# A change to a kernel

A Trainium2 kernel in raw Bass. Each change is traced through the code before it is run; then its result is given, and at the end why.

## The inputs

From the reference program:

~~~python
kernel_name = 'mk_gnn_ffn_d1_gnn_r8_8d9202'
~~~

The reference program's inputs, by name, type and shape:

~~~text
x: float32 [6250, 256]
src: int32 [206250]
dst: int32 [206250]
L0_gnn_W: float32 [256, 256]
L0_gnn_b: float32 [256]
L0_gnn_prelu_a: float32 [256]
L0_ffn_Wr: float32 [256, 8]
L0_ffn_br: float32 [8]
L0_ffn_W1: float32 [8, 256, 512]
L0_ffn_b1: float32 [8, 512]
L0_ffn_W2: float32 [8, 512, 256]
L0_ffn_b2: float32 [8, 256]
L0_ffn_gamma: float32 [256]
L0_ffn_beta: float32 [256]
~~~

## The kernel

This version passes the check below. Parts that the changes do not touch are left out, as marked.

~~~python
import itertools
from contextlib import ExitStack
import concourse.bass as bass
from concourse import mybir
ALU = mybir.AluOpType
ACT = mybir.ActivationFunctionType
AXX = mybir.AxisListType.X
F32 = mybir.dt.float32
F32R = mybir.dt.float32r
BF16 = mybir.dt.bfloat16
I32 = mybir.dt.int32
U32 = mybir.dt.uint32
ds = bass.ds
P = 128
# ... lines 15 to 17 left out
GN = 8
GROUPS = P // GN
CPG = 3
WINDOWS = ((0, 3), (2, 6), (5, 8))
CUTS = (0, 2, 3, 5, 6, 8)
ROWS = GROUPS * CPG
STEPS = 4
# ... lines 25 to 30 stand in the diff
U = 9
# ... lines 32 to 38 stand in the diff
    return -(-(-(-E // P)) // RANGE) * RANGE
def padded_edges(E):
    return P * edge_columns(E) + max(P * U, P * GCH, edge_columns(E))
def gnn_ffn_kernel(nc, a, out, E):
    x, src, dst, pairs = a["x"], a["src"], a["dst"], a["pairs"]
    N, D = out.shape
    NX, _, F = a["W1"].shape
    T = -(-N // P)
    REST = N - (T - 1) * P
    KD, KF = D // P, F // P
    COLS = edge_columns(E)
    EDGES = P * COLS
    KEYS = GN * T
    GROUP_BITS = GROUPS.bit_length() - 1
    NCUT = len(CUTS)
    assert GROUPS == 1 << GROUP_BITS and NCUT * T <= 512
    MID = KEYS // 2
# ... lines 56 to 61 left out
    NRANGE = COLS // RANGE
    BATCH = P * U
    MAXB = -(-EDGES // BATCH) + 1
    BIG = float(EDGES)
    CAP = float(-(-N * CAPACITY_FACTOR // NX))
    GT = 3
    NG = (T - 1) // GT
    HELD, FIRST, SQUARED, FIX_FROM, EARLY = 24, 12, 22, 22, 16
# ... lines 70 to 76 stand in the diff
    WARM = (12, 12, 2)
    CF = TOP_K * KF
    GF = 4
    GATHERED = sorted(d for first in GFIRST for d in range(first, T - 3, GCYCLE))
# ... lines 81 to 90 stand in the diff
            hi = DENSE.index(d + 1) + 1
            q, n = (i - lo) * STEPS + s, (hi - lo) * STEPS - 1
# ... lines 93 to 97 left out
        m, lo, hi = items(i, s)
# ... lines 99 to 105 left out
    x1_dram = nc.dram_tensor("x1_dram", (T * P, D), F32, kind="Internal").ap()
    h_table = nc.dram_tensor("h_table", (T * P, 2 * D), F32, kind="Internal").ap()
    with ExitStack() as ctx:
        def sb(name, shape, dt=F32):
            return ctx.enter_context(nc.sbuf_tensor(name, shape, dt))
# ... lines 111 to 113 left out
        ident = sb("ident", [P, P])
        ident_r = sb("ident_r", [P, P], F32R)
# ... lines 116 to 124 stand in the diff
        bias_bc = sb("bias_bc", [P, D])
# ... lines 126 to 159 stand in the diff
        mean = sb("mean", [P, T])
        sd = sb("sd", [P, T])
# ... lines 162 to 165 left out
        xin = sb("xin", [P, 2, D])
        x1 = sb("x1", [P, 2, D])
# ... lines 168 to 185 left out
        def tenants(at, end=REGION_END):
            place_at = [at]
            def take(name, shape, dt=F32):
# ... lines 189 to 193 left out
                assert place_at[0] <= end
                return t
            return take
        room = tenants(RING_AT, TAB_AT)
        row = room("row", [P, RING, 2 * D], F32R)
        hot_row = room("hot_row", [P, RING, P], F32R)
# ... lines 200 to 212 stand in the diff
        xmv = room("xmv", [P, T, 2])
        room = tenants(RING_AT, TAB_AT)
# ... lines 215 to 217 left out
        room = tenants(ADJ_AT)
        adj = [room(f"adj{k}", [P, P * T], F32R) for k in range(2)]
        xs = tenants(ADJ_AT)("xs", [P, T, D])
        y_tab = tenants(TAB_AT)("y_tab", [P, HELD, 2 * D])
        room = tenants(TAB_AT + EARLY * 2 * D * WORD, ADJ_AT)
# ... lines 223 to 240 left out
        room = tenants(ADJ_AT)
# ... lines 242 to 256 left out
        room = tenants(TAB_AT)
# ... lines 258 to 274 left out
        bank_pairs = [ctx.enter_context(nc.psum_tensor(f"banks{i}", [P, 2, 512], F32)) for i in range(4)]
        banks = [bank_pairs[i // 2][:, i % 2, :] for i in range(8)]
        h_ps, turn_ps, deg = banks[0:2], banks[2:4], banks[4]
        cum_ps, off_ps, flag_ps = banks[5], banks[6], banks[7]
# ... lines 279 to 285 stand in the diff
        held = sem("held")
        consts = sem("consts")
# ... lines 288 to 310 left out
        total_kept = sem("total_kept")
# ... lines 312 to 323 left out
        cum_made = sem("cum_made")
        off_made = sem("off_made")
        flag_made = sem("flag_made")
# ... lines 327 to 336 left out
        tile_by_sp = [sem(f"tile_by_sp{k}") for k in range(2)]
        x1_by_sp = [sem(f"x1_by_sp{k}") for k in range(2)]
        raw_in = [sem(f"raw_in{k}") for k in range(2)]
        raw_free = sem("raw_free")
        decoded = sem("decoded")
        edges_turned = sem("edges_turned")
        turned_kept = sem("turned_kept")
        hot_ready = sem("hot_ready")
        bank_ready = sem("bank_ready")
        bank_kept = sem("bank_kept")
        loop_added = sem("loop_added")
# ... lines 348 to 351 left out
        tile_in = [sem(f"tile_in{k}") for k in range(2)]
        x1_stored = [sem(f"x1_stored{k}") for k in range(2)]
# ... lines 354 to 394 left out
        done = sem("done")
# ... lines 396 to 402 stand in the diff
        NORM = 5
# ... lines 404 to 408 left out
        def hold(eng, semaphore, value):
            eng.wait_ge(semaphore, value)
# ... lines 411 to 419 stand in the diff
            return buf[:, ds(t, 1), :].rearrange("p o d -> p (o d)")
# ... lines 421 to 450 left out
        def _(sp):
# ... lines 452 to 460 left out
            for buf, name in ((bias_bc, "b"), (slope_bc, "prelu_a")):
                sp.dma_start(buf[:, :], a[name].rearrange("(o n) -> o n", o=1).to_broadcast([P, D])).then_inc(weights_in, 16)
            def load_late():
                sp.dma_start(b1_rows[:, :], a["b1"].rearrange("e (k p) -> (e k) p", p=P)).then_inc(late_in, 16)
# ... lines 465 to 487 stand in the diff
                        m = GATHERED.index(d)
                        sp.wait_ge(row_used, (m + 1) * GCH)
                        load_list(m + 2)
                    if d == GATHERED[-1]:
                        sp.wait_ge(row_used, NGATH * GCH)
                        load_late()
                for d in (T - 2, T - 1):
                    landed, value = x1_landed(d)
                    sp.wait_ge(landed, value)
                sp.sem_inc(x1_out, T)
            with sp.Else():
# ... lines 499 to 503 left out
                with sp.Fori(0, T) as d:
                    start, n, first = block_edges(sp, d)
                    with sp.Fori(0, n) as j:
                        b = first + j
                        at = nc.s_assert_within(start + j * BATCH, 0, EDGES, skip_runtime_bounds_check_because="a block's last batch starts before its last edge")
# ... lines 509 to 537 left out
        def _(pool):
# ... lines 539 to 541 left out
            for buf, value in ((ident[:, :], 0.0), (eps[:, :], LN_EPS), (ones[:, :], 1.0), (W[:, :, 0:1], -1.0 / (D * ROOT))):
                g.memset(buf, value).then_inc(first_consts, 1)
            pool.wait_ge(first_consts, N_FIRST - 1)
            g.affine_select(out=ident[:, :], in_=ident[:, :], compare_op=ALU.not_equal, fill=1.0, base=0,
                            pattern=[[-1, P]], channel_multiplier=1).then_inc(first_consts, 1)
            g.iota(position[:, :], [[0, SEGS], [1, SEG]], base=1, channel_multiplier=0, allow_small_or_imprecise_dtypes=True).then_inc(position_made, 1)
# ... lines 548 to 568 stand in the diff
            g.memset(zacc[:, :], 0.0).then_inc(zacc_clear, 1)
            pool.wait_ge(zacc_clear, 1)
            def store_x1(d, k):
                hold(pool, epi, d * EPI + (2 * EPI + 5))
                g.dma_start(x1_dram[ds(d * P, P), :], x1[:, k, :]).then_inc(x1_stored[k], 16)
            def finish_x1(k, stored):
                hold(pool, x1_stored[k], stored)
                pool.sem_inc(x1_out, 1)
            def load_x1():
                for k in range(2):
# ... lines 579 to 596 stand in the diff
                        pool.wait_ge(h_kept, 16 * len(TABLE_PARTS))
# ... lines 598 to 601 left out
                    g.indirect_dma_start(
                        out=row[:, u, :].bitcast(F32), out_offset=None, in_=h_table,
# ... lines 604 to 635 stand in the diff
                for d in (2 * GT - 2, 2 * GT - 1):
                    landed, value = x1_landed(d)
                    pool.wait_ge(landed, value)
                load_x1()
            with pool.Else():
                tab_made(pool)
                for buf, pattern, m in ((gpos, [[RANGE, NRANGE]], COLS), (block_node, [[P, T]], 0), (batch_starts, [[BATCH, MAXB]], 0)):
# ... lines 643 to 645 left out
                def gathers(d):
                    load_tile(d, 0)
                    _, n, first = block_edges(pool, d)
                    with pool.Fori(0, n) as j:
                        b = first + j
                        for h, (lo, hi) in enumerate(PARTS):
                            pool.wait_ge(src_in[h], (b + 1) * 16)
                            for u in range(lo, hi):
                                hold(pool, slot_free, b * U + (u + 1))
                                g.indirect_dma_start(
                                    out=rows[:, u, :], out_offset=None, in_=h_table,
                                    in_offset=bass.IndirectOffsetOnAxis(ap=src_ix[h][:, u - lo:u - lo + 1], axis=0),
# ... lines 658 to 690 left out
        def _(dve):
            v = nc.vector
            pro = [0]
            def step(ins):
                pro[0] += 1
                ins.then_inc(dve_pro, 1)
# ... lines 697 to 788 left out
                    degree_step(i * 2 + 1, 1)
# ... lines 790 to 796 stand in the diff
            for j in range(CPG):
                step(v.tensor_scalar(row_is[:, j:j + 1], row_j[:, :], float(j), None, ALU.is_equal))
            dve.wait_ge(deg_ready, 1)
            step(v.tensor_copy(deg_sb[:, :], deg[:, 0:T]))
            settled()
            v.tensor_scalar(deg_loop[:, :], deg_sb[:, :], 1.0, None, ALU.add).then_inc(deg_kept, 1)
            def root_of(lo, hi):
                v.scalar_tensor_tensor(out=scale[:, lo:hi], in0=xmv[:, lo:hi, 1], scalar=LN_EPS, in1=deg_loop[:, lo:hi],
                                       op0=ALU.add, op1=ALU.mult).then_inc(root_in, 1)
            dve.wait_ge(deg_kept, 1)
            dve.wait_ge(square_made, FIRST)
# ... lines 808 to 826 stand in the diff
            settled()
            step(v.tensor_tensor(width[:, 2, :], cut[:, 5, :], later[:, 1, :], ALU.subtract))
            settled()
            v.tensor_scalar(width[:, :, :], width[:, :, :], float(P), None, ALU.is_gt, ALU.add, accum_out=lost[:, :]).then_inc(lost_made, 1)
            v.tensor_scalar(wide_block[:, :], wide_block[:, :], float(P * GCH), None, ALU.is_gt, ALU.add, accum_out=over_wide[:, :]).then_inc(lost_made, 1)
            step(v.tensor_scalar(pick[:, 0, :], cut[:, 0, :], row_is[:, 0:1], None, ALU.mult))
            settled()
            step(v.scalar_tensor_tensor(out=pick[:, 1, :], in0=later[:, 0, :], scalar=row_is[:, 1:2], in1=pick[:, 0, :], op0=ALU.mult, op1=ALU.add))
# ... lines 835 to 841 stand in the diff
            x_stats(dve_tiles[at + 7:at + 9])
            dve.wait_ge(flag_made, 1)
            v.tensor_copy(flag[:, :], flag_ps[0:1, 0:1]).then_inc(flag_ready, 1)
            x_stats(dve_tiles[at + 9:])
# ... lines 846 to 888 left out
            def x1_stats(d, k, alone):
# ... lines 890 to 894 left out
                else:
                    landed, value = tile_landed(d)
                    dve.wait_ge(landed, value)
                    if d >= 2:
                        landed, value = x1_landed(d - 2)
# ... lines 900 to 906 left out
            def x1_norm(d, k, n=P):
# ... lines 908 to 911 left out
                v.scalar_tensor_tensor(out=zacc[0:n, :], in0=x1[0:n, k, :], scalar=rstd[0:n, ds(d, 1)], in1=zacc[0:n, :],
                                       op0=ALU.mult, op1=ALU.add).then_inc(zsum_done, 1)
            def shifts(lo, hi, means):
                dve.wait_ge(epi, (hi + 2) * EPI)
                v.scalar_tensor_tensor(out=shift[:, lo:hi], in0=means, scalar=-1.0, in1=rstd[:, lo:hi], op0=ALU.mult, op1=ALU.mult).then_inc(shift_ready, 1)
            def shift_total():
# ... lines 918 to 954 stand in the diff
                        if lo == 0 and hi:
# ... lines 956 to 958 left out
                            v.tensor_scalar(own_dst[:, :], lists[:, m % 2, :, 1], -1.0, float(P * GATHERED[m]), ALU.mult, ALU.add).then_inc(own_dst_made, 1)
                def rows_of(b):
# ... lines 961 to 981 stand in the diff
                    if b > 1:
                        x1_stats(d, d % 2, 0)
                among = pro[0]
                last_scales(lambda: decode(0))
                dve.wait_ge(key_made, 1)
# ... lines 987 to 996 stand in the diff
                    rows_of(b)
# ... lines 998 to 1003 stand in the diff
                x1_sum(T - 1, acc[LAST])
# ... lines 1005 to 1008 left out
            with dve.Else():
# ... lines 1010 to 1019 left out
                shape = [P, T, NRANGE]
# ... lines 1021 to 1219 left out
        def _(act):
# ... lines 1221 to 1272 left out
            def last_tiles(between):
                for t in range(SPLIT, T):
                    tile_step(t, between.get(t))
            def deviation(d):
                act.wait_ge(epi, d * EPI + (2 * EPI + 7))
# ... lines 1278 to 1286 stand in the diff
                        at = (s_ * SG + 2 * j) * GN
                        s.copy(adj[k][:, :].rearrange("p (q n) -> p q n", n=P)[:, :, at:at + 2 * GN].rearrange("p q (b n) -> p q b n", b=2),
                               bank_pairs[j][:, :, 0:KEYS].rearrange("p b (n q) -> p q b n", q=T)).then_inc(bank_kept, 2)
                def keep_first(i):
                    act.wait_ge(bank_ready, i + 1 + 2 * SG)
                    s.copy(adj[0][:, :].rearrange("p (q n) -> p q n", n=P)[:, :, i * GN:(i + 1) * GN],
                           first_ps[i % 3][:, 0:KEYS].rearrange("p (n q) -> p q n", q=T)).then_inc(bank_kept, 1)
                def hot_rows(i, s_):
# ... lines 1295 to 1302 left out
                    if made:
                        act.wait_ge(squared, made[-1] + 1)
                        first, n = made[0] % RING, len(made)
                        for lo, hi in ((first, min(first + n, RING)), (0, max(first + n - RING, 0))):
                            if hi > lo:
                                hot = hot_row[:, lo:hi, :].rearrange("p u n -> p (u n)")
                                s.activation(hot, hot.bitcast(F32), ACT.Relu, scale=-1.0, bias=ones[:, 0:1]).then_inc(hot_row_made, hi - lo)
                def counts(b):
                    k = b % 2
                    d = DENSE[b - 2]
                    beside = b > 2 and d - 1 in GATHERED
                    if b > 2:
# ... lines 1315 to 1329 stand in the diff
                deviation(T - 2)
                act.wait_ge(epi, (T - 1) * EPI + (2 * EPI + 7))
# ... lines 1332 to 1393 left out
        def _(pe):
# ... lines 1395 to 1438 left out
            with pe.If(by_runs(pe)):
                for c in range(RSTEPS):
                    k = c % 2
                    pe.wait_ge(ones_ready, c * 2 + 2)
                    for q in range(SC):
                        last = mm(deg[:, 0:T], hot_src[:, k, :, q], hot_run[k][:, q // PAIR, :, q % PAIR],
# ... lines 1445 to 1449 left out
            with pe.Else():
                pe.wait_ge(consts, N_CONSTS)
                mm(deg[:, 0:T], zero[:, :], zero[:, 0:T], start=True, stop=True)
                def count(c, k):
                    pe.wait_ge(ones_ready, c * 2 + 2)
                    for q in range(SC):
                        last = mm(deg[:, 0:T], hot_src[:, k, :, q], hot_blk[k][:, :, q], start=False, stop=True, skip_group_check=True)
# ... lines 1457 to 1462 left out
            pe.sem_inc(deg_ready, 1)
# ... lines 1464 to 1481 stand in the diff
                pe.wait_ge(rt, 1)
                for q in range(KD):
                    last = mm(rt_ps[0:1, 0:NX], zmean[:, q:q + 1], Wr[:, q, :], start=(q == 0), stop=(q == KD - 1))
                last.then_inc(rt_pe, 1)
            def zacc_sums():
                mm(zsum[:, 0:KD], ones[:, :], shift_sum[:, :].to_broadcast([P, KD]), start=True, stop=True, skip_group_check=True)
                for q in range(KD):
                    mm(zsum[:, q:q + 1], zacc[:, q * P:(q + 1) * P], ones[:, 0:1], start=False, stop=True, skip_group_check=True)
            def last_shift():
                pe.wait_ge(shift_ready, 3)
                mm(zsum[:, 0:KD], ones[0:REST, :], shift[0:REST, T - 1:T].to_broadcast([REST, KD]), start=False, stop=True, skip_group_check=True).then_inc(zsum_ready, 1)
            def stay_warm(n):
                for _ in range(n):
# ... lines 1495 to 1506 stand in the diff
                    pe.wait_ge(hot_ready, b * ((1 + CPG) * STEPS) + (1 + CPG) * (s + 1))
                    for g in range(SG):
                        pe.wait_ge(bank_kept, b * (STEPS * SG) + (s * SG + g + 1))
                        for j, (lo, hi) in enumerate(WIN):
                            last = mm(adj_ps[g][:, lo:hi], hot_src[:, kk, :, j * SG + g], hot_win[kk][j][:, g // PAIR, :, g % PAIR],
                                      start=(j == 0), stop=True, skip_group_check=True)
                        last.then_inc(bank_ready, 1)
                def count_first(i):
# ... lines 1515 to 1518 left out
                    for j, (lo, hi) in enumerate(WIN):
                        last = mm(first_ps[i % 3][:, lo:hi], hot_src[:, s % 2, :, j * SG + g], hot_win[s % 2][j][:, g // PAIR, :, g % PAIR],
                                  start=(j == 0), stop=True, skip_group_check=True)
                    last.then_inc(bank_ready, 1)
                def add_rows(i, lo, hi):
                    k, d = i % 2, DENSE[i]
                    order_of = [q for q in range(T) if q != d] + [d]
                    for at in range(lo, hi):
# ... lines 1527 to 1529 left out
                        last = mm(acc[k][:, :], adj[k][:, q * P:(q + 1) * P], tab[:, q, :], start=(at == 0), stop=(at == T - 1), skip_group_check=True)
# ... lines 1531 to 1533 left out
                def add_gathered(i, s):
                    m, lo, hi = items(i, s)
                    for j in range(lo, hi):
# ... lines 1537 to 1541 left out
                        if j < GCH:
                            pe.wait_ge(hot_row_made, n + 1)
                            pe.wait_ge(row_in[n % RING], n // RING * 16 + 16)
                            mm(acc_row[:, :], hot_row[:, n % RING, :], row[:, n % RING, :], start=(j == 0), stop=False, skip_group_check=True).then_inc(row_used, 1)
                        else:
                            mm(acc_row[:, :], ident_r[:, :], tab[:, GATHERED[m], :], start=False, stop=True, skip_group_check=True).then_inc(acc_ready, 1)
                def window(i):
# ... lines 1549 to 1556 stand in the diff
                                sums_free(pe, DENSE[i - 2])
                        add_gathered(i, s)
                        add_rows(i, cuts[s], cuts[s + 1])
# ... lines 1560 to 1572 stand in the diff
                    window(i)
# ... lines 1574 to 1583 left out
            with pe.Else():
# ... lines 1585 to 1588 left out
                for k in range(2):
                    last = nc.tensor.transpose(lim_ps[k][0:T, 0:P], lim[:, k, :], ident[:, :])
# ... lines 1591 to 1699 left out
~~~

## The check

Each version is built for the chip and then run in the instruction-level simulator with its race detector on. The run must end, and the outputs must be finite and agree with the reference within bounds. A version can fail by a data race, a semaphore race, a deadlock, NaN or inf, wrong values, a read of memory that it has not written, or a refusal by the build. The simulator fills memory that was never written with NaN and refuses most reads of bytes that still belong to an earlier tile.

## Change 1, to the kernel above

~~~diff
--- before.py
+++ after.py
@@ -25,6 +25,8 @@
 SG = GROUPS // STEPS
 SC = SG * CPG
 PAIR = 2
+HALF = 64
+BOTH = HALF + ROWS
 SEGS = 12
 SLOTS = 8
 USED = 7
@@ -32,7 +34,7 @@
 PARTS = ((0, 3), (3, 6), (6, 9))
 RANGE = 48
 GCH = 35
-GFIRST, GCYCLE = (5, 9), 9
+GFIRST, GCYCLE = (5,), 4
 RING = 9
 def edge_columns(E):
     assert RANGE % (2 * SC) == 0
@@ -70,7 +72,7 @@
     FIX_ENDS = [min(HELD, max(0, t + 1 - FIX_FROM)) for t in range(T)]
     ROOT_AT, KEY_AT = 13, 7
     SPLIT = HELD + 3
-    HOT_AT, COUNT_AT, NEXT_AT = SPLIT + 1, SPLIT + 6, SPLIT + 18
+    HOT_AT, COUNT_AT = SPLIT + 1, SPLIT + 6
     assert COUNT_AT + GROUPS == T
     assert FIX_ENDS[-1] == HELD and FIX_ENDS[HELD - 1] < FIRST
     ROOT = float(D) ** 0.5
@@ -81,10 +83,27 @@
     FROM = 2
     DENSE = [d for d in range(T) if d not in GATHERED]
     ND, NGATH, ITEMS = len(DENSE), len(GATHERED), GCH + 1
-    BY_SP = 4
+    NP = (ND + 1) // 2
+    def even_runs(cols):
+        at = 0
+        while at < len(cols):
+            n = 1
+            while at + n < len(cols) and cols[at + n] - cols[at + n - 1] == cols[min(at + 1, len(cols) - 1)] - cols[at]:
+                n += 1
+            yield at, n, cols[at], cols[at + 1] - cols[at] if n > 1 else 1
+            at += n
+    def picks(cols, every):
+        for r in range(every):
+            for at, n, col, step in even_runs(cols[r::every]):
+                first = r + at * every
+                yield slice(first, first + (n - 1) * every + 1, every), slice(col, col + (n - 1) * step + 1, step)
+    HALVES = [(h * HALF, h * HALF + ROWS, list(picks(DENSE[h::2], GCYCLE - 1))) for h in range(2)]
+    LISTED = list(picks(GATHERED, 1))
+    N_KEYS = sum(len(cols) for _, _, cols in HALVES)
+    N_STARTS = N_KEYS + len(LISTED)
     TABLE_PARTS = ((0, 8), (HELD, 32), (8, 16), (32, 40), (16, HELD), (40, T))
     LAST = (ND - 1) % 2
-    assert DENSE[ND - 3:] == [T - 3, T - 2, T - 1] and BY_SP % 2 == 0 and DENSE[FROM + 2] + 1 >= BY_SP <= GATHERED[0] and NGATH % 2 == 0
+    assert DENSE[ND - 3:] == [T - 3, T - 2, T - 1] and NGATH % len(GFIRST) == 0 and ROWS <= HALF
     def items(i, s):
         lo = FROM
         for m, d in enumerate(GATHERED):
@@ -116,9 +135,8 @@
         iota = sb("iota", [P, P])
         iota_src = sb("iota_src", [P, P, SC], BF16)
         iota_key = sb("iota_key", [P, KEYS, PAIR], BF16)
-        order = sb("order", [ROWS, ROWS], BF16)
+        order = sb("order", [BOTH, BOTH], BF16)
         ones = sb("ones", [P, P])
-        zero = sb("zero", [P, P])
         dinv = sb("dinv", [P, T])
         eps = sb("eps", [P, 1])
         neg_half = sb("neg_half", [P, 1])
@@ -126,34 +144,34 @@
         slope_bc = sb("slope_bc", [P, D])
         Wr = sb("Wr", [P, KD, NX])
         br = sb("br", [1, NX])
-        block_key = sb("block_key", [ROWS, T])
-        row_i = sb("row_i", [ROWS, 1], I32)
-        row_g = sb("row_g", [ROWS, 1], I32)
-        row_j = sb("row_j", [ROWS, 1], I32)
-        row_key = sb("row_key", [ROWS, 1])
-        row_is = sb("row_is", [ROWS, CPG])
-        first_key = sb("first_key", [ROWS, T])
+        row_i = sb("row_i", [BOTH, 1], I32)
+        row_g = sb("row_g", [BOTH, 1], I32)
+        row_j = sb("row_j", [BOTH, 1], I32)
+        row_key = sb("row_key", [BOTH, 1])
+        row_is = sb("row_is", [BOTH, CPG])
+        first_key = sb("first_key", [BOTH, NP])
         unsorted = sb("unsorted", [P, 1])
         overfull = sb("overfull", [P, 1])
         deg_sb = sb("deg_sb", [P, T])
-        lost = sb("lost", [ROWS, 1])
+        lost = sb("lost", [BOTH, 1])
         wide_block = sb("wide_block", [1, NGATH])
         over_wide = sb("over_wide", [1, 1])
-        starts = sb("starts", [ROWS, T], I32)
+        starts = sb("starts", [BOTH, NP], I32)
+        list_starts = sb("list_starts", [1, NGATH], I32)
         runs_flag = sb("runs_flag", [1, 1], I32)
         flag = sb("flag", [1, 1], I32)
         hot_src = sb("hot_src", [P, 2, P, SC], BF16)
         hot_key = sb("hot_key", [P, 2, WIN_AT[CPG]], BF16)
-        raw = sb("raw", [ROWS, 2, P, 2], I32)
+        raw = sb("raw", [BOTH, 2, P, 2], I32)
         own_dst = sb("own_dst", [P, GCH])
-        blk_i = sb("blk_i", [ROWS, P], I32)
-        wide = sb("wide", [ROWS, P])
-        place_row = sb("place_row", [ROWS, P], BF16)
-        key_row = sb("key_row", [ROWS, P], BF16)
+        blk_i = sb("blk_i", [BOTH, P], I32)
+        wide = sb("wide", [BOTH, P])
+        place_row = sb("place_row", [BOTH, P], BF16)
+        key_row = sb("key_row", [BOTH, P], BF16)
         hot_win = [[hot_key[:, k, WIN_AT[j]:WIN_AT[j + 1]].rearrange("p (b n c) -> p b n c", b=SG // PAIR, c=PAIR) for j in range(CPG)] for k in range(2)]
         hot_blk = [hot_key[:, k, 0:T * SC].rearrange("p (n c) -> p n c", c=SC) for k in range(2)]
         hot_run = [hot_key[:, k, 0:T * SC].rearrange("p (b n c) -> p b n c", b=SC // PAIR, c=PAIR) for k in range(2)]
-        turned = sb("turned", [P, 2, 2, ROWS], BF16)
+        turned = sb("turned", [P, 2, 2, BOTH], BF16)
         deg_loop = sb("deg_loop", [P, T])
         scale = sb("scale", [P, T])
         mvb = sb("mvb", [P, 2])
@@ -200,13 +218,15 @@
         lists = room("lists", [P, 2, GCH, 2], I32)
         room = tenants(RING_AT, TAB_AT)
         W = room("W", [P, KD, D + 1])
-        below = room("below", [P, NCUT, ROWS])
+        below = room("below", [P, NCUT, 2 * HALF])
         before = room("before", [T, NCUT, T])
-        total = room("total", [T, ROWS])
-        cut = room("cut", [ROWS, NCUT, T])
-        later = room("later", [ROWS, CPG - 1, T])
-        width = room("width", [ROWS, CPG, T])
-        pick = room("pick", [ROWS, 2, T])
+        total = room("total", [T, BOTH])
+        cut = room("cut", [BOTH, NCUT, T])
+        later = room("later", [BOTH, CPG - 1, T])
+        width = room("width", [BOTH, CPG, T])
+        pick = room("pick", [BOTH, 2, T])
+        zero = room("zero", [P, P])
+        block_key = room("block_key", [BOTH, NP])
         turned_x = room("turned_x", [P, 2, D])
         iota_blk = room("iota_blk", [P, T, PAIR], BF16)
         xstats = room("xstats", [P, T, 6])
@@ -279,7 +299,7 @@
         adj_ps, acc, zsum, rt_ps = banks[0:SG], banks[4:6], banks[6], banks[7]
         first_ps = banks[4:7]
         acc_row = banks[6]
-        edge_ps = banks[7][:, 0:2 * ROWS]
+        edge_ps = banks[7][:, 0:2 * BOTH]
         lim_ps = banks[0:2]
         table_ps = [banks[2][0:1, 128 * k:128 * k + T] for k in range(3)]
         zt_ps, h1_ps, y_ps = banks[0:2], banks[2:6], banks[6:8]
@@ -396,7 +416,7 @@
         res_stored = [sem(f"res_stored{k}") for k in range(2)]
         res_free = sem("res_free")
         N_FIRST = 5
-        N_CONSTS = 10 + NCUT
+        N_CONSTS = 11 + NCUT + N_KEYS
         N_WEIGHTS = 16 * 4
         N_LATE = 16 * 3
         EPI = 8
@@ -411,9 +431,9 @@
             if not isinstance(value, int):
                 eng.sem_inc(held, 1)
         def tile_landed(d):
-            return (tile_by_sp[d % 2], (d - BY_SP) // 2 * 16 + 16) if d >= BY_SP else (tile_in[d % 2], d // 2 * 16 + 16)
+            return tile_by_sp[d % 2], d // 2 * 16 + 16
         def x1_landed(d):
-            return (x1_by_sp[d % 2], (d - BY_SP) // 2 * 16 + 16) if d >= BY_SP else (x1_stored[d % 2], d // 2 * 16 + 16)
+            return x1_by_sp[d % 2], d // 2 * 16 + 16
         def sums_free(eng, d):
             eng.wait_ge(epi, d * EPI + (2 * EPI + 2))
         def tile(buf, t):
@@ -465,23 +485,24 @@
                 for buf, name in ((gamma_bc, "gamma"), (beta_bc, "beta")):
                     sp.dma_start(buf[:, :], a[name].rearrange("(o n) -> o n", o=1).to_broadcast([P, D])).then_inc(late_in, 16)
             def load_list(m):
-                at = sp.value_load(starts[0:1, GATHERED[m]:GATHERED[m] + 1], min_val=0, max_val=2 * EDGES)
+                at = sp.value_load(list_starts[0:1, m:m + 1], min_val=0, max_val=2 * EDGES)
                 sp.dma_start(lists[:, m % 2, :, :], pairs.rearrange("e s -> (e s)")[ds(at, 2 * P * GCH)].rearrange("(p c s) -> p c s", c=GCH, s=2)).then_inc(list_in[m % 2], 16)
             with sp.If(is_dense(sp)):
+                for d in range(2):
+                    sp.dma_start(xin[:, d, :], x[d * P:(d + 1) * P, :]).then_inc(tile_by_sp[d], 16)
                 for lo, hi in TABLE_PARTS:
                     if lo < HELD:
                         sp.wait_ge(lo_fixed, hi)
                     else:
                         sp.wait_ge(lo_made, hi - HELD)
                     sp.dma_start(h_table[lo * P:hi * P, :].rearrange("(t p) d -> p t d", p=P), tab[:, lo:hi, :].bitcast(F32)).then_inc(h_kept, 16)
-                sp.wait_ge(starts_ready, 1)
+                sp.wait_ge(starts_ready, N_STARTS)
                 tab_made(sp)
                 for m in range(2):
                     load_list(m)
-                for d in range(BY_SP - 2, T):
+                for d in range(T):
                     sp.wait_ge(epi, d * EPI + (2 * EPI + 5))
-                    if d >= BY_SP:
-                        sp.dma_start(x1_dram[d * P:(d + 1) * P, :], x1[:, d % 2, :]).then_inc(x1_by_sp[d % 2], 16)
+                    sp.dma_start(x1_dram[d * P:(d + 1) * P, :], x1[:, d % 2, :]).then_inc(x1_by_sp[d % 2], 16)
                     if d + 2 < T:
                         sp.dma_start(xin[:, d % 2, :], x[(d + 2) * P:(d + 3) * P, :]).then_inc(tile_by_sp[d % 2], 16)
                     if d in GATHERED[:NGATH - 2]:
@@ -548,21 +569,26 @@
             for buf, pattern, base in ((iota_blk, [[1, T], [0, PAIR]], 0), (iota_src, [[1, P], [0, SC]], 0), (iota_wide, [[1, KEYS]], -MID)):
                 g.iota(buf[:], pattern, base=base, channel_multiplier=0, allow_small_or_imprecise_dtypes=True).then_inc(iota_made, 1)
             for buf, pattern, base, m in ((iota[:, :], [[1, P]], 0, 0),
-                                          (block_key[:, :], [[-P * T, T]], 0, 0),
                                           (row_i[:, :], [[0, 1]], 0, 1)):
                 g.iota(buf, pattern, base=base, channel_multiplier=m, allow_small_or_imprecise_dtypes=True).then_inc(consts, 1)
             for buf, value in ((order[:, :], 0.0), (zero[:, :], 0.0), (before[:, :, :], 1.0),
-                               (below[:, :, :], 1.0), (neg_half[:, :], -0.5)):
+                               (below[:, :, :], 1.0), (block_key[:, :], 0.0), (starts[:, :], 0), (neg_half[:, :], -0.5)):
                 g.memset(buf, value).then_inc(consts, 1)
-            pool.wait_ge(consts, N_CONSTS - 3 - NCUT)
+            pool.wait_ge(consts, 8)
             g.affine_select(out=before[:, :, :], in_=before[:, :, :], compare_op=ALU.is_gt, fill=0.0, base=0,
                             pattern=[[0, NCUT], [1, T]], channel_multiplier=-1).then_inc(consts, 1)
             g.affine_select(out=order[:, :], in_=order[:, :], compare_op=ALU.not_equal, fill=1.0, base=0,
-                            pattern=[[-1, ROWS]], channel_multiplier=1).then_inc(consts, 1)
+                            pattern=[[-1, BOTH]], channel_multiplier=1).then_inc(consts, 1)
+            for lo, hi, cols in HALVES:
+                pool.wait_ge(consts, 11 + (len(HALVES[0][2]) if lo else 0))
+                for slots, blocks in cols:
+                    g.iota(block_key[lo:hi, slots], [[-blocks.step, len(range(slots.start, slots.stop, slots.step))]], base=-blocks.start,
+                           channel_multiplier=0, allow_small_or_imprecise_dtypes=True).then_inc(consts, 1)
+            pool.wait_ge(consts, 11 + N_KEYS)
             for i, node in enumerate(CUTS):
-                cols = below[:, i, :].rearrange("p (j g) -> p j g", j=CPG)
+                cols = below[:, i, :].rearrange("p (j g) -> p j g", g=GROUPS)
                 g.affine_select(out=cols, in_=cols, compare_op=ALU.is_gt, fill=0.0, base=node,
-                                pattern=[[0, CPG], [GN, GROUPS]], channel_multiplier=-1).then_inc(consts, 1)
+                                pattern=[[0, 2 * HALF // GROUPS], [GN, GROUPS]], channel_multiplier=-1).then_inc(consts, 1)
             def load_tile(d, k):
                 g.dma_start(xin[:, k, :], x[ds(d * P, P), :]).then_inc(tile_in[k], 16)
             pool.sem_inc(zsum_done, 2)
@@ -579,18 +605,14 @@
                     g.dma_start(x1f[:, k, :, :], x1_group(k, GT)).then_inc(x1_in[k], 16)
             with pool.If(is_dense(pool)):
                 last_row, last_edge = pool.to_reg(T * P - 1), pool.to_reg(2 * EDGES)
-                def load_edges(i):
-                    k = i % 2
-                    pool.wait_ge(raw_free, i + 1)
+                def load_edges(q):
+                    k = q % 2
+                    pool.wait_ge(raw_free, q + 1)
                     g.indirect_dma_start(
                         out=raw[:, k, :, :].rearrange("r p s -> r (p s)"), out_offset=None,
                         in_=pairs[0:EDGES + P, :].rearrange("(r p) s -> r (p s)", p=P),
-                        in_offset=bass.IndirectOffsetOnAxis(ap=starts[:, DENSE[i]:DENSE[i] + 1], axis=1),
+                        in_offset=bass.IndirectOffsetOnAxis(ap=starts[:, q:q + 1], axis=1),
                         bounds_check=last_edge).then_inc(raw_in[k], 16)
-                def add_loop(i):
-                    pool.wait_ge(bank_kept, i * (STEPS * SG) + (STEPS * SG + SG))
-                    own = adj[i % 2][:, DENSE[i] * P:(DENSE[i] + 1) * P]
-                    g.tensor_tensor(own, own.bitcast(F32), ident[:, :], ALU.add).then_inc(loop_added, 1)
                 def gather(n):
                     m, c, u = n // GCH, n % GCH, n % RING
                     if n == 0:
@@ -604,32 +626,19 @@
                         in_offset=bass.IndirectOffsetOnAxis(ap=lists[:, m % 2, c, 0:1], axis=0),
                         bounds_check=last_row).then_inc(row_in[u], 16)
                 def ends(i):
-                    d = DENSE[i]
                     for n in followers(i, STEPS - 1):
                         gather(n)
-                    if i + 1 < ND:
-                        add_loop(i + 1)
-                    if i + 4 < ND:
-                        load_edges(i + 4)
+                    if i % 2 and i + 5 < ND:
+                        load_edges((i + 5) // 2)
                     for s in range(STEPS - 1):
                         for n in followers(i + 1, s):
                             gather(n)
                     if i == FROM - 2:
                         for n in range(RING):
                             gather(n)
-                    if d < BY_SP:
-                        store_x1(d, d % 2)
-                        if d + 2 < BY_SP:
-                            load_tile(d + 2, d % 2)
-                        landed, value = x1_landed(d)
-                        pool.wait_ge(landed, value)
-                pool.wait_ge(starts_ready, 1)
-                for i in range(3):
-                    load_edges(i)
-                load_tile(0, 0)
-                load_tile(1, 1)
-                load_edges(3)
-                add_loop(0)
+                pool.wait_ge(starts_ready, N_STARTS)
+                for q in range(3):
+                    load_edges(q)
                 for i in range(ND):
                     ends(i)
                 pool.wait_ge(acc_ready, T)
@@ -790,7 +799,7 @@
             at = RSTEPS - 1
             dve.wait_ge(consts, N_CONSTS)
             step(v.tensor_scalar(row_g[:, :], row_i[:, :], GROUPS - 1, None, ALU.bitwise_and))
-            step(v.tensor_scalar(row_j[:, :], row_i[:, :], GROUP_BITS, None, ALU.logical_shift_right))
+            step(v.tensor_scalar(row_j[:, :], row_i[:, :], HALF - 1, GROUP_BITS, ALU.bitwise_and, ALU.logical_shift_right))
             x_stats(dve_tiles[at:at + 2])
             settled()
             step(v.tensor_scalar(row_key[:, :], row_g[:, :], float(-KEYS), float(-MID), ALU.mult, ALU.add))
@@ -808,19 +817,19 @@
             root_of(0, FIRST)
             x_stats(dve_tiles[at + 2:at + 3])
             dve.wait_ge(cum_made, 1)
-            v.tensor_copy(total[:, :], cum_ps[0:T, 0:ROWS]).then_inc(total_kept, 1)
+            v.tensor_copy(total[:, :], cum_ps[0:T, 0:BOTH]).then_inc(total_kept, 1)
             settled()
-            v.tensor_scalar(first_key[:, :], block_key[:, :], row_key[:, :], None, ALU.add).then_inc(decoded, 1)
+            v.scalar_tensor_tensor(out=first_key[:, :], in0=block_key[:, :], scalar=float(P * T), in1=row_key[:, :].to_broadcast([BOTH, NP]),
+                                   op0=ALU.mult, op1=ALU.add).then_inc(decoded, 1)
             x_stats(dve_tiles[at + 3:at + 7])
             dve.wait_ge(off_made, 1)
-            step(v.tensor_copy(cut[:, :, :], off_ps[0:ROWS, 0:NCUT * T].rearrange("p (i t) -> p i t", t=T)))
+            step(v.tensor_copy(cut[:, :, :], off_ps[0:BOTH, 0:NCUT * T].rearrange("p (i t) -> p i t", t=T)))
             settled()
             step(v.scalar_tensor_tensor(out=later[:, 0, :], in0=cut[:, 0, :], scalar=float(P), in1=cut[:, 2, :], op0=ALU.add, op1=ALU.min))
             step(v.tensor_tensor(width[:, 0, :], cut[:, 1, :], cut[:, 0, :], ALU.subtract))
-            for at, first in enumerate(GFIRST):
-                half = NGATH // 2
-                last = first + (half - 1) * GCYCLE
-                step(v.tensor_tensor(wide_block[:, at * half:(at + 1) * half], cut[0:1, 0, first + 1:last + 2:GCYCLE], cut[0:1, 0, first:last + 1:GCYCLE], ALU.subtract))
+            for slots, blocks in LISTED:
+                after = slice(blocks.start + 1, blocks.stop + 1, blocks.step)
+                step(v.tensor_tensor(wide_block[:, slots], cut[0:1, 0, after], cut[0:1, 0, blocks], ALU.subtract))
             settled()
             step(v.scalar_tensor_tensor(out=later[:, 1, :], in0=later[:, 0, :], scalar=float(P), in1=cut[:, 4, :], op0=ALU.add, op1=ALU.min))
             step(v.tensor_tensor(width[:, 1, :], cut[:, 3, :], later[:, 0, :], ALU.subtract))
@@ -835,7 +844,11 @@
             settled()
             step(v.scalar_tensor_tensor(out=pick[:, 0, :], in0=later[:, 1, :], scalar=row_is[:, 2:3], in1=pick[:, 1, :], op0=ALU.mult, op1=ALU.add))
             settled()
-            v.tensor_scalar(starts[:, :], pick[:, 0, :], 2.0, None, ALU.mult).then_inc(starts_ready, 1)
+            for lo, hi, cols in HALVES:
+                for slots, blocks in cols:
+                    v.tensor_scalar(starts[lo:hi, slots], pick[lo:hi, 0, blocks], 2.0, None, ALU.mult).then_inc(starts_ready, 1)
+            for slots, blocks in LISTED:
+                v.tensor_scalar(list_starts[:, slots], pick[0:1, 0, blocks], 2.0, None, ALU.mult).then_inc(starts_ready, 1)
             dve.wait_ge(root_made, 2)
             v.reciprocal(dinv[:, :], sd[:, :]).then_inc(scale_ready, 1)
             v.reciprocal(scale[:, 0:FIRST], sd1[:, 0:FIRST]).then_inc(scale_ready, 1)
@@ -918,37 +931,44 @@
                 dve.wait_ge(shift_ready, 1)
                 v.tensor_reduce(shift_sum[:, :], shift[:, 0:T - 1], AXX, ALU.add).then_inc(shift_ready, 1)
             with dve.If(is_dense(dve)):
-                def decode(b):
-                    k = b % 2
+                def decode(q):
+                    k = q % 2
                     source, target = raw[:, k, :, 0], raw[:, k, :, 1]
-                    dve.wait_ge(raw_in[k], b // 2 * 16 + 16)
+                    dve.wait_ge(raw_in[k], q // 2 * 16 + 16)
                     v.tensor_scalar(blk_i[:, :], source, P.bit_length() - 1, None, ALU.logical_shift_right).then_inc(decoded, 1)
-                    dve.wait_ge(decoded, b * 4 + 2)
-                    dve.wait_ge(edges_turned, b + 1)
+                    dve.wait_ge(decoded, q * 4 + 2)
+                    dve.wait_ge(edges_turned, q + 1)
                     v.scalar_tensor_tensor(out=place_row[:, :], in0=blk_i[:, :], scalar=float(-P), in1=source, op0=ALU.mult, op1=ALU.add).then_inc(decoded, 1)
                     v.scalar_tensor_tensor(out=wide[:, :], in0=target, scalar=float(T), in1=blk_i[:, :], op0=ALU.mult, op1=ALU.add).then_inc(decoded, 1)
-                    dve.wait_ge(decoded, b * 4 + 4)
+                    dve.wait_ge(decoded, q * 4 + 4)
                     dve.sem_inc(raw_free, 1)
-                    v.tensor_scalar(key_row[:, :], wide[:, :], first_key[:, DENSE[b]:DENSE[b] + 1], float(MID), ALU.add, ALU.min).then_inc(decoded, 1)
-                def source_rows(b, k, s):
+                    v.tensor_scalar(key_row[:, :], wide[:, :], first_key[:, q:q + 1], float(MID), ALU.add, ALU.min).then_inc(decoded, 1)
+                def add_loop(i):
+                    dve.wait_ge(bank_kept, i * (STEPS * SG) + (STEPS * SG + SG))
+                    own = adj[i % 2][:, DENSE[i] * P:(DENSE[i] + 1) * P]
+                    v.tensor_tensor(own, own.bitcast(F32), ident[:, :], ALU.add).then_inc(loop_added, 1)
+                def rows_turned(b, v_):
+                    at = b % 2 * HALF
+                    return turned[:, b // 2 % 2, v_, at:at + ROWS]
+                def source_rows(b, s):
                     kk = s % 2
                     if s == 0:
-                        dve.wait_ge(turned_kept, b + 1)
+                        dve.wait_ge(turned_kept, b // 2 + 1)
                     dve.wait_ge(bank_ready, b * (STEPS * SG) + (s + 1) * SG)
                     v.tensor_tensor(hot_src[:, kk, :, :].rearrange("p n (j c) -> p n j c", j=CPG), iota_src[:, :, :].rearrange("p n (j c) -> p n j c", j=CPG),
-                                    turned[:, k, 0, :].rearrange("p (o j g) -> p o j g", o=1, j=CPG)[:, :, :, s * SG:(s + 1) * SG].to_broadcast([P, P, CPG, SG]),
+                                    rows_turned(b, 0).rearrange("p (o j g) -> p o j g", o=1, j=CPG)[:, :, :, s * SG:(s + 1) * SG].to_broadcast([P, P, CPG, SG]),
                                     ALU.is_equal).then_inc(hot_ready, 1)
-                def key_rows(b, k, s, j):
+                def key_rows(b, s, j):
                     lo, hi = WIN[j]
                     at = j * GROUPS + s * SG
                     shape = [P, SG // PAIR, hi - lo, PAIR]
                     v.tensor_tensor(hot_win[s % 2][j], iota_key[:, lo:hi, :].rearrange("p (o n) c -> p o n c", o=1).to_broadcast(shape),
-                                    turned[:, k, 1, at:at + SG].rearrange("p (b o c) -> p b o c", o=1, c=PAIR).to_broadcast(shape),
+                                    rows_turned(b, 1)[:, at:at + SG].rearrange("p (b o c) -> p b o c", o=1, c=PAIR).to_broadcast(shape),
                                     ALU.is_equal).then_inc(hot_ready, 1)
-                def hot_step(b, k, s):
-                    source_rows(b, k, s)
+                def hot_step(b, s):
+                    source_rows(b, s)
                     for j in range(CPG):
-                        key_rows(b, k, s, j)
+                        key_rows(b, s, j)
                 def own_nodes(i):
                     for s in range(STEPS):
                         m, lo, hi = items(i, s)
@@ -961,21 +981,22 @@
                     k = b % 2
                     d = DENSE[b - 2]
                     beside = b > 2 and d - 1 in GATHERED
-                    hot_step(b, k, 0)
-                    if b + 1 < ND:
-                        decode(b + 1)
-                    hot_step(b, k, 1)
+                    hot_step(b, 0)
+                    if b % 2 and b + 1 < ND:
+                        decode((b + 1) // 2)
+                    hot_step(b, 1)
                     if b > 2:
                         x1_norm(DENSE[b - 3], DENSE[b - 3] % 2)
                     if beside:
                         x1_sum(d - 1, acc_row)
                     own_nodes(b - 1)
-                    hot_step(b, k, 2)
+                    hot_step(b, 2)
+                    add_loop(b - 1)
                     if beside:
                         x1_stats(d - 1, (d - 1) % 2, 0)
                     elif b > 1:
                         x1_sum(d, acc[k])
-                    hot_step(b, k, 3)
+                    hot_step(b, 3)
                     if beside:
                         x1_norm(d - 1, (d - 1) % 2)
                         x1_sum(d, acc[k])
@@ -987,10 +1008,9 @@
                 between = {}
                 for s in range(STEPS):
                     at = HOT_AT + s * (1 + CPG)
-                    between[at] = lambda s=s: source_rows(0, 0, s)
+                    between[at] = lambda s=s: source_rows(0, s)
                     for j in range(CPG):
-                        between[at + 1 + j] = lambda s=s, j=j: key_rows(0, 0, s, j)
-                between[NEXT_AT] = lambda: decode(1)
+                        between[at + 1 + j] = lambda s=s, j=j: key_rows(0, s, j)
                 last_tiles(between)
                 v.tensor_copy(ident_r[:, :], ident[:, :]).then_inc(consts, 1)
                 for b in range(1, ND):
@@ -998,6 +1018,7 @@
                 x1_norm(T - 3, (T - 3) % 2)
                 x1_sum(T - 2, acc[1 - LAST])
                 x1_stats(T - 2, (T - 2) % 2, 0)
+                add_loop(ND - 1)
                 x1_norm(T - 2, (T - 2) % 2)
                 shifts(0, T - 1, mean[:, 0:T - 1])
                 shift_total()
@@ -1278,9 +1299,9 @@
                 s.copy(mean[:, ds(d, 1)], mvb[:, 0:1]).then_inc(sd2_made, 1)
                 s.activation(sd[:, 0:1], mvb[:, 1:2], ACT.Sqrt, bias=eps[:, :]).then_inc(sd2_made, 1)
             with act.If(is_dense(act)):
-                def keep_edges(b, k):
-                    act.wait_ge(edges_turned, b + 2)
-                    s.copy(turned[:, k, :, :].rearrange("p v r -> p (v r)"), edge_ps).then_inc(turned_kept, 1)
+                def keep_edges(q):
+                    act.wait_ge(edges_turned, q + 2)
+                    s.copy(turned[:, q % 2, :, :].rearrange("p v r -> p (v r)"), edge_ps).then_inc(turned_kept, 1)
                 def keep_counts(b, k, s_):
                     for j in range(SG // 2):
                         act.wait_ge(bank_ready, b * (STEPS * SG) + (s_ * SG + 2 * j + 2 + 2 * SG))
@@ -1315,15 +1336,14 @@
                         deviation(DENSE[b - 3])
                     for s_ in range(STEPS):
                         keep_counts(b, k, s_)
-                        if s_ == 1 and b + 1 < ND:
-                            keep_edges(b + 1, 1 - k)
+                        if s_ == 1 and b % 2 and b + 1 < ND:
+                            keep_edges((b + 1) // 2)
                         if s_ == 1 and beside:
                             deviation(d - 1)
                         hot_rows(b - 1 + (s_ + 1) // STEPS, (s_ + 1) % STEPS)
-                keep_edges(0, 0)
+                keep_edges(0)
                 last_tiles({t: (lambda i=t - 1 - COUNT_AT: keep_first(i)) for t in range(COUNT_AT + 1, T)})
                 keep_first(GROUPS - 1)
-                keep_edges(1, 1)
                 for b in range(1, ND):
                     counts(b)
                 deviation(T - 3)
@@ -1464,18 +1484,18 @@
             at = 6 + RSTEPS
             pe.wait_ge(consts, N_CONSTS)
             pe.wait_ge(deg_kept, 1)
-            mm(cum_ps[0:T, 0:ROWS], deg_sb[:, :], ones[:, 0:ROWS], start=True, stop=True).then_inc(cum_made, 1)
+            mm(cum_ps[0:T, 0:BOTH], deg_sb[:, :], ones[:, 0:BOTH], start=True, stop=True).then_inc(cum_made, 1)
             tiles(at, at + 1)
             pe.wait_ge(total_kept, 1)
-            mm(off_ps[0:ROWS, 0:NCUT * T], total[:, :], before[:, :, :].rearrange("p i t -> p (i t)"), start=True, stop=True)
+            mm(off_ps[0:BOTH, 0:NCUT * T], total[:, :], before[:, :, :].rearrange("p i t -> p (i t)"), start=True, stop=True)
             for i in range(NCUT):
-                last = mm(off_ps[0:ROWS, i * T:(i + 1) * T], below[:, i, :], deg_sb[:, :], start=False, stop=True, skip_group_check=True)
+                last = mm(off_ps[0:BOTH, i * T:(i + 1) * T], below[:, i, 0:BOTH], deg_sb[:, :], start=False, stop=True, skip_group_check=True)
             last.then_inc(off_made, 1)
             tiles(at + 1, at + 4)
             pe.wait_ge(lost_made, 2)
             mm(flag_ps[0:1, 0:1], unsorted[:, :], ones[:, 0:1], start=True, stop=False)
             mm(flag_ps[0:1, 0:1], over_wide[:, :], ones[0:1, 0:1], start=False, stop=False)
-            mm(flag_ps[0:1, 0:1], lost[:, :], ones[0:ROWS, 0:1], start=False, stop=True).then_inc(flag_made, 1)
+            mm(flag_ps[0:1, 0:1], lost[0:ROWS, :], ones[0:ROWS, 0:1], start=False, stop=True).then_inc(flag_made, 1)
             tiles(at + 4, SPLIT)
             pe.wait_ge(weights_in, N_WEIGHTS)
             def logits():
@@ -1495,12 +1515,12 @@
                     mm(banks[2][:, :], hot_src[:, 0, :, 0], hot_key[:, 0, 0:512], start=True, stop=True)
             pe.wait_ge(flag_ready, 1)
             with pe.If(is_dense(pe)):
-                def turn_edges(b, first=False):
-                    pe.wait_ge(decoded, b * 4 + 5)
-                    if not first:
-                        pe.wait_ge(turned_kept, b)
+                def turn_edges(q):
+                    pe.wait_ge(decoded, q * 4 + 5)
+                    if q:
+                        pe.wait_ge(turned_kept, q)
                     for i, row in enumerate((place_row, key_row)):
-                        last = mm(edge_ps[:, i * ROWS:(i + 1) * ROWS], row[:, :], order[:, :], start=True, stop=True)
+                        last = mm(edge_ps[:, i * BOTH:(i + 1) * BOTH], row[:, :], order[:, :], start=True, stop=True)
                     last.then_inc(edges_turned, 1)
                 def count_edges(b, s):
                     kk = s % 2
@@ -1549,8 +1569,8 @@
                     for s in range(STEPS):
                         if i and i + 1 < ND:
                             count_edges(i + 1, s)
-                        if s == 1 and i and i + 2 < ND:
-                            turn_edges(i + 2)
+                        if s == 1 and i and i % 2 == 0 and i + 2 < ND:
+                            turn_edges((i + 2) // 2)
                         if s == 0:
                             pe.wait_ge(bank_kept, i * (STEPS * SG) + (STEPS * SG + SG))
                             if i > 1:
@@ -1560,13 +1580,12 @@
                         if i == 0:
                             count_edges(1, s)
                             if s == 1:
-                                turn_edges(2)
-                turn_edges(0, first=True)
+                                turn_edges(1)
+                turn_edges(0)
                 for t in range(SPLIT, T):
                     tiles(t, t + 1)
                     if t >= COUNT_AT:
                         count_first(t - COUNT_AT)
-                turn_edges(1)
                 tab_made(pe)
                 pe.wait_ge(bank_kept, SG + GROUPS)
                 for i in range(ND):
~~~

### Trace

1. Hunks in order.
- `HALF` 64, `BOTH` 112; `GFIRST, GCYCLE = (5,), 4`; `NEXT_AT` and `BY_SP` removed.
- `NP`, `picks`, `HALVES`, `LISTED`, `N_KEYS`, `N_STARTS` added.
- Row buffers grow to 112 partitions; `starts` and `first_key` get `NP` columns; `list_starts` is new.
- `zero` and `block_key` move into the `RING_AT` room; `below` gets 128 columns.
- `edge_ps` is 224 columns of bank 7; `N_CONSTS` changes; `tile_landed` and `x1_landed` use SP semaphores only.
- SP, in the dense arm: all `xin` loads and `x1` stores; waits on `N_STARTS`.
- Pool: new memsets, iotas and `consts` waits; `load_edges` per pair; `add_loop` and early tile DMAs removed.
- DVE: `row_j`, `first_key`, `wide_block`, `starts`, `decode(q)`, `add_loop`, `rows_turned`.
- ACT `keep_edges(q)`; PE shapes and `turn_edges(q)`.

2. Numbers. `COUNT_AT` 33 + 16 gives T = 49. `GATHERED` = 5, 9, …, 45 (11), ND = 38, NP = 19, and the assert holds. Even half: 0, 2, 4, 7, 10, 12, 15, …, 47. Residue 0 splits into (0, 7) and (15…47, step 8); residues 1 and 2 are 2…42 and 4…44. The odd half splits into (1, 8), (16…48), 3…43, 6…46. So `N_KEYS` = 8, all 19 slots per half are covered, `LISTED` has one run, `N_STARTS` = 9. `wide_block` takes `6:47:4` minus `5:46:4`, 11 elements each.

3. Does `consts` add up? 2 iotas + 7 memsets = 9, two selects make 11, 8 iotas make 19, 6 selects make 25 = `11 + NCUT + N_KEYS`. `wait_ge(consts, 8)` leaves one of nine uncovered. The Trainium skill, "TensorE: Matmul & The Clock Gate", states that GPSIMD is strict FIFO per Q7 core, and a Pool instruction completes when all eight cores are done, so the ninth, `neg_half`, is the one left. The iotas wait for 11 and 15, after the `block_key` memset. DVE writes `starts` after `dve.wait_ge(consts, N_CONSTS)`.

4. Are rows 48–63 defined? `starts` and `block_key` are memset to 0, so those rows gather from offset 0. `row_j` is 3 there, `row_is` 0, `cut` finite, since `below` is filled over 128 columns by `[[0, 8], [8, 16]]`. `rows_turned` reads columns 0–47 or 64–111 only, and the flag reads `lost[0:ROWS]`. Rows 64–111 give `row_j` 0–2 through the mask 63. `first_key` = −d·P·T + `row_key`, the old value for block d. The padding never reaches a result.

5. Space and aliasing. `acc` holds 2D = 512, so D = 256. The early room sums to 2056 + 3072 + 1176 + 448 + 1176 + 392 + 588 + 392 + 512 + 76 + 2048 + 196 + 1176 + 392 = 13700 bytes. The first room already needs 18432 + 4608 + 560 = 23600 below `TAB_AT`. `zero` and `block_key` lie under `row`. The first gather follows `pool.wait_ge(starts_ready, N_STARTS)`, `load_edges(2)` (after `decode(0)`, which waits for the `first_key` increment) and `h_kept`. The one printed read of `zero` comes before `deg_ready`. Any later read would be in lines left out.

6. Edge loads. The initial increments of `raw_free` and `edges_turned` are left out; the wait formulas are unchanged with q for b. Pool loads q = 0, 1, 2, then `ends(1)` loads 3, `ends(17)` loads 11, `ends(31)` loads 18. DVE decodes 0 first, then 1 at b = 1, 9 at b = 17, 18 at b = 35. Load q waits for `decode(q-2)` in `rows_of(2q-5)`, and is needed only in `rows_of(2q-1)`. No cycle forms.

7. Turn and keep. PE turns 0, then 1 in window 0, 2 in window 2, 18 in window 34. ACT keeps q in `counts(2q-1)`, last 18 at b = 35. `source_rows` waits `turned_kept >= b//2+1`: 1 for b = 1, 2 for b = 2, 19 for b = 37, and 19 increments exist. Can `keep_edges(q)` overwrite `turned[q%2]` under readers 2q−4 and 2q−3? It follows `turn_edges(q)`, issued after `count_edges(2q-1, 1)`, whose `hot_ready` wait covers those readers. Bank 7 alternates by `turned_kept >= q` and `edges_turned >= q+2`; both matmuls use `start=True` on disjoint columns and nothing accumulates.

8. `add_loop` on DVE. `add_loop(0)` waits `bank_kept >= 20`, the value PE waits for as `SG + GROUPS`. It follows `hot_step(1, 2)`, which waits `bank_ready >= 28`: 8 initial (from `i + 1 + 2 * SG`) + 16 + the 4 of `count_edges(1, 0)`. PE issues that at the end of s = 0, while `order_of` puts block d last. For i ≥ 1, `count_edges(i+1, 0)` precedes every `add_rows`. The `loop_added` wait and `cuts` are left out. `add_loop(37)` waits 612 = 38·16 + 4, reached in `counts(37)`, whose waits rest on DVE work issued earlier. Calls run 0…36 in the loop plus 37. Both inputs are SBUF from partition 0; its neighbours touch `hot_win`, `x1` and `acc`, not `adj`. An F32R output on DVE also appears in `tensor_copy(ident_r…)`.

9. SP tiles. Tiles 0 and 1 raise `tile_by_sp[d]` to 16, matching `tile_landed`; tile 2 gives 32, tile 48 gives 400. Each reload waits `epi >= d*8+21`, the wait of the old `store_x1`. Store d+2 cannot join store d in flight, because `x1_stats` waits `x1_landed(d - 2)`. The removed Pool waits on stores 0–3 are replaced: `x1_landed(4)` and `(5)` are 48, three serialised stores on each semaphore, before `load_x1`. The two first `xin` loads now start earlier; no printed prologue line touches `xin`.

10. Gather schedule. `items` gives windows 2–5 for block 5 and three windows for each later block, ending at `hi` = 36. SP loads lists 0 and 1, then m+2 for m = 0…8, up to list 10. `list_starts[m]` is twice `pick[0, 0, GATHERED[m]]`, read after all nine `starts_ready` increments.

11. Legality. Matmul outputs are 49×112, 112×294 and 128×112, each inside one bank. Sliced operands start at partition 0 or 64, with input and output on the same partitions. `row_j` chains two bitwise operations on int32.

12. Weighing. No printed line yields a fault. The riskiest new access is the DVE update of `adj` in `add_loop`, closed by its `bank_kept` wait and by the left-out `loop_added` wait; next is the reuse of `turned`, closed in step 7. The remaining risk lies in left-out uses of `xin` or `zero`. The version is expected to pass.

Verdict before the run: it passes the check (chance of passing: 80 in 100).

### Result

The version passed the check. It also gave the right result on a Trainium2 chip.

## Why change 1 passed

A near version failed with a data race:

~~~text
RaceCondition: Serialization hazard (Pool instruction with Q7 core 4 writing SBUF partitions 64-79 then Pool instruction with Q7 core 0 writing SBUF partitions 64-79): the earlier instruction is Pool instruction #25 and engine Pool is only synchronized with Pool instructions through #22 when the current instruction issues; two Q7 cores both reading, or both writing, the same 16 SBUF partitions at the same time can corrupt data and hang the Pool engine (seen on trn2 hardware). Make the Pool engine wait for the earlier instruction's completion before it issues the current one.
Earlier instruction:
[cut]
~~~

From that version to this one:

~~~diff
--- before.py
+++ after.py
@@ -581,7 +581,9 @@
                             pattern=[[-1, BOTH]], channel_multiplier=1).then_inc(consts, 1)
             for lo, hi, cols in HALVES:
+                pool.wait_ge(consts, 11 + (len(HALVES[0][2]) if lo else 0))
                 for slots, blocks in cols:
                     g.iota(block_key[lo:hi, slots], [[-blocks.step, len(range(slots.start, slots.stop, slots.step))]], base=-blocks.start,
                            channel_multiplier=0, allow_small_or_imprecise_dtypes=True).then_inc(consts, 1)
+            pool.wait_ge(consts, 11 + N_KEYS)
             for i, node in enumerate(CUTS):
                 cols = below[:, i, :].rearrange("p (j g) -> p j g", g=GROUPS)
~~~

The most fragile place is the new run of Pool iotas into `block_key[lo:hi, slots]`. `HALVES` gives partitions 0–47 and 64–111, four iotas each, so `N_KEYS` is 8. In a Pool compute instruction the Q7 cores are counted from the operand's start partition. The iotas starting at 64 therefore write partitions 64–79 with core 0, while an operand starting at 0 reaches them with core 4.

The deciding rule comes from the message: two Q7 cores must not both write the same 16 partitions at once. The Trainium skill, "GPSIMD Engine Reference", adds that consecutive Pool instructions are no barrier between the cores.

In the near version an instruction with core 4 on 64–79, likely the `order` select, was followed by one with core 0, likely the first iota of the second half. Synchronisation through #22 with the earlier instruction at #25 fits `pool.wait_ge(consts, 8)` as the last wait: `neg_half`, `before`, `order`.

`pool.wait_ge(consts, 11 + (len(HALVES[0][2]) if lo else 0))` waits for 11, then 15, so both selects and the first four iotas are complete. `pool.wait_ge(consts, 11 + N_KEYS)`, 19, separates the core-0 iotas from the `below` selects, whose core 4 writes 64–79; no run shown here drops it alone.

The trace in hindsight. The trace missed the main risk: step 3 counted the waits at 11 and 15 but read them as ordering after the `block_key` memset, and never examined the wait at 19 or the core shift at partition 64. Step 12 ranked `add_loop` riskiest. Steps 3 and 6–9 carried the forecast through correct counts.

The sum in step 8 stands: `keep_first(i)` waits `i + 1 + 2 * SG`, 24 at i = 15, and the 4 increments of `count_edges(1, 0)` make 28.

Steps 5, 6, 8 and 9 rested on left-out lines; the run settles `zero`, `xin`, `raw_free` and `loop_added` for these inputs.

To carry over. When a change adds Pool compute instructions whose operand starts at a partition other than 0, count the Q7 cores from that start partition and check for a completion wait both before and after them against neighbouring Pool instructions that write the same 16 partitions, even in another buffer.
